# A change to a kernel

A Trainium2 kernel in raw Bass. Each change is traced through the code before it is run; then its result is given, and at the end why.

## The inputs

The reference program's inputs, by name, type and shape:

~~~text
L0_attn_x: float32 [16, 512, 128]
L0_attn_Wq: float32 [16, 64, 128]
L0_attn_bq: float32 [16, 64]
L0_attn_Wk: float32 [16, 64, 128]
L0_attn_bk: float32 [16, 64]
L0_attn_Wv: float32 [16, 64, 128]
L0_attn_bv: float32 [16, 64]
L0_attn_proj: float32 [1024, 128]
L0_ffn_W: float32 [128, 128]
L0_ffn_Wp: float32 [32, 128]
L0_ffn_bp: float32 [32]
L0_ffn_sim: float32 [32, 4]
L0_ffn_temp: float32 [1]
L0_ffn_Wd0: float32 [1, 128]
L0_ffn_Wu0: float32 [128, 1]
L0_ffn_Wd1: float32 [2, 128]
L0_ffn_Wu1: float32 [128, 2]
L0_ffn_Wd2: float32 [4, 128]
L0_ffn_Wu2: float32 [128, 4]
L0_ffn_Wd3: float32 [8, 128]
L0_ffn_Wu3: float32 [128, 8]
~~~

## The kernel

This version passes the check below. Parts that the changes do not touch are left out, as marked.

~~~python
from contextlib import ExitStack
import concourse.bass as bass
from concourse import mybir
F32 = mybir.dt.float32
F32R = mybir.dt.float32r
ALU = mybir.AluOpType
ACT = mybir.ActivationFunctionType
AX_X = mybir.AxisListType.X
P = 128
NBATCH, S, E = 16, 512, 128
H, DH = 16, 64
NPAIR = H // 2
NBLK = S // P
RANKS = (1, 2, 4, 8)
NEXP = len(RANKS)
RMAX = max(RANKS)
PROJ = 32
PARTS, PART = 3, NEXP * RMAX
GATED = PARTS * PART
NRD = PROJ + PART
LN_EPS = 1e-5
CLAMP_MAX = 4.605170185988092
L2_EPS = 1e-12
L2_EPS_SQ = 1e-24
INV_SCALE = 1.0 / DH ** 0.5
MASKED = -1e30
HUGE = 3e38
UNITS = NPAIR * NBLK
OCT = 8
NOCT = H // OCT
OCT_PAIRS = OCT // 2
OCT_STEPS = OCT_PAIRS * NBLK
ROWS = S // H
HALF = OCT * ROWS
LAG_T = 3
LAG_PV = (9, 9)
LAG_Z = 10
LAG_OUT = ((27, 31, 35, 39), (25, 27, 31, 35))
NROT = 4
JOBS = {}
LEAD = {"k": NBLK, "q": NBLK + 1}
# ... lines 42 to 47 left out
V_STEPS = (29, 30, 2, 6, 10, 14, 18, 22)
for _n, _s in enumerate(V_STEPS):
    JOBS[_s] = ("v", _n)
AHEAD = (25, 27, 28, 29, 30, 31)
FIRST_X, FIRST_Q, FIRST_K = 25, 27, 28
LATER = (29, 30, 31)
MOVED_STEPS = sorted(_s for _s in JOBS if JOBS[_s][0] in LEAD)
KEY_AHEAD = max(_s for _s in JOBS if JOBS[_s][0] == "k")
COPIES = {"q": 4, "k": 4}
HI_KINDS = ("q", "k", "xt")
STEP_ROUTER, STEP_GATED = 1, 17
STEP_EVAC, STEP_BASE, STEP_OUT, STEP_FINAL, STEP_LORA = 20, 24, 21, 21, 24
STEPS_STATS, STEP_AGGR, STEP_VAR = (5, 9), 13, 17
STEP_RSTD, STEP_CENTRE, STEP_SCALE = 18, 19, 21
STEP_XRES = 28
STEP_PRODUCTS, STEP_UNORM, STEP_EXPERTS = 3, 6, 11
R_CHAIN = 14
R_FIRST = 12
def bank_of(s):
    return s % 2
def evacuated(s):
    if s % NBLK == 1:
        return [s - 1, s]
    return [] if (s - 1) % NBLK == 1 else [s - 1]
def count_jobs(s, kinds=None):
    jobs = [j for j in JOBS if bank_of(j) == bank_of(s) and (kinds is None or JOBS[j][0] in kinds)]
    return len([j for j in jobs if j in AHEAD]) + len([j for j in jobs if j <= s]), len(jobs)
class Counts:
    def __init__(self, eng, b):
        self.eng, self.b, self.base = eng, b, {}
    def at(self, per_batch, k):
        if isinstance(self.b, int):
            return self.b * per_batch + k
        if per_batch not in self.base:
            self.base[per_batch] = self.eng.snap(self.b * per_batch)
        return self.base[per_batch] + k if k else self.base[per_batch]
    def fixed(self, value):
        if not isinstance(value, int):
            self.eng.compute_val(value)
        return value
    def head(self, s, h):
        return self.at(2 * UNITS, 2 * s + h + 1)
    def unit(self, s):
        return self.at(UNITS, s + 1)
    def values(self, p, h):
        return self.at(H, 2 * p + h + 1)
    def pair(self, p):
        return self.at(NPAIR, p + 1)
    def moved(self, p):
        per_pair = 16 * (COPIES["q"] + COPIES["k"])
        by_pool = 16 * 4 if p % 2 == 0 else 0
        return self.at(per_pair * NPAIR // 2, per_pair * (p // 2 + 1) - by_pool)
    def oct(self, o):
        return self.at(NOCT, o + 1)
    def job(self, s, back=0):
        n, per_batch = count_jobs(s)
        return self.at(per_batch, n - back * per_batch)
    def hi(self, s, back=0):
        n, per_batch = count_jobs(s, HI_KINDS)
        return self.at(per_batch, n - back * per_batch)
def due(s, lag, every, first, tail):
    n, rest = divmod(s - lag, every)
    return None if rest or (first and n < 0) or (tail and n >= 0) else n
def wait(eng, semaphore, value):
    if not isinstance(value, int) or value > 0:
        eng.wait_ge(semaphore, value)
def own(h):
    return slice(DH * h, DH * h + DH)
def other(h):
    return own(1 - h)
def width(s):
    return P * (s % NBLK + 1)
def build(nc, x, Wq, bq, Wk, bk, Wv, bv, proj, W, Wp, bp, sim, temp, Wd, Wu, out):
    with ExitStack() as ctx:
        def sb(name, shape, dt=F32):
            return ctx.enter_context(nc.sbuf_tensor(name, shape, dt))
        def psum(name):
            return ctx.enter_context(nc.psum_tensor(name, [P, S], F32))
        def sem(name):
            return ctx.enter_context(nc.semaphore(name))
        scores = [psum(f"scores{h}") for h in range(2)]
        ptp = [psum(f"ptp{h}") for h in range(2)]
        zp = psum("zp")
        outp = psum("outp")
        jobp = [psum(f"jobp{n}") for n in range(2)]
        parts = [(0, 0, zp), (1, 0, outp), (2, 0, zp), (0, 1, ptp[0]), (1, 1, ptp[1]), (2, 1, zp)]
        w_hi = [sb(f"w_hi{n}", [P, H * DH], F32R) for n in range(3)]
        w_lo = [sb(f"w_lo{n}", [P, H * DH], F32R) for n in range(3)]
        proj_hi = sb("proj_hi", [P, NPAIR, E], F32R)
        proj_lo = sb("proj_lo", [P, NPAIR, E], F32R)
        small_in = sb("small_in", [P, 3, P])
        bqk_in = sb("bqk_in", [2 * NPAIR, P])
        wt_hi = sb("wt_hi", [P, E], F32R)
        wt_lo = sb("wt_lo", [P, E], F32R)
        wrd = sb("wrd", [P, NRD])
        up_parts = sb("up_parts", [P, PARTS, PART], F32R)
        wut = sb("wut", [P, E], F32R)
        bvt = sb("bvt", [P, P])
        late_rows = sb("late_rows", [P, 1])
        bias_hi = sb("bias_hi", [P, E], F32R)
        bqk = sb("bqk", [P, 2 * NPAIR])
        bp_b = sb("bp_b", [P, PROJ])
        sim_b = sb("sim_b", [P, PROJ, NEXP])
        sim_sq = sb("sim_sq", [P, PROJ, NEXP])
        sim_unit = sb("sim_unit", [P, NEXP, PROJ])
        simn = sb("simn", [P, NEXP, PROJ])
        sim_norm = sb("sim_norm", [P, 4, NEXP])
        temp_b = sb("temp_b", [P, 1])
        temp_c = sb("temp_c", [P, 1])
        gate_scale = sb("gate_scale", [P, 1])
        ident = sb("ident", [P, P])
        mask = sb("mask", [P, S])
        power = sb("power", [P, 2, NBLK])
        xin = sb("xin", [P, NBLK, E])
        stats = sb("stats", [P, NBLK, 6])
        meanvar = sb("meanvar", [P, NBLK, 2])
        eps = sb("eps", [P, NBLK])
        var_eps = sb("var_eps", [P, NBLK])
        rstd = sb("rstd", [P, NBLK])
        xn = sb("xn", [P, NBLK, E])
# ... lines 168 to 173 left out
        osb = sb("osb", [P, NBLK, E])
        q_parts = sb("q_parts", [P, 2, 2, S], F32R)
        k_twice = sb("k_twice", [P, 2, 2, S], F32R)
        k_low = sb("k_low", [P, 2, 2, S], F32R)
        q_hi = sb("q_hi", [P, 2, S], F32R)
        q_lo = sb("q_lo", [P, 2, S], F32R)
        k_hi = sb("k_hi", [P, S], F32R)
        k_lo = sb("k_lo", [P, S], F32R)
        v_sb = sb("v_sb", [P, NBLK, H * DH])
        nmax = sb("nmax", [P, NROT, 2])
        den = sb("den", [P, NROT, 2])
        rden = sb("rden", [P, NROT, 2])
        prob = sb("prob", [P, NROT, 2, S])
        pt = sb("pt", [P, 2, 2, NBLK, S])
        w_in = [pt[:, n // 2, n % 2, 0:2, :].rearrange("p a (c e) -> p (a c) e", e=E) for n in range(3)]
# ... lines 189 to 200 left out
        row = sb("row", [P, 5, NBLK])
# ... lines 202 to 238 left out
        xn_ready = sem("xn_ready")
        s_ready = sem("s_ready")
        sm_ready = sem("sm_ready")
        p_ready = sem("p_ready")
        r_ready = sem("r_ready")
# ... lines 244 to 256 left out
        xq_lo_ready = sem("xq_lo_ready")
        own_copied = sem("own_copied")
        tiles_set = sem("tiles_set")
        job_hi = [sem(f"job_hi{n}") for n in range(2)]
# ... lines 261 to 270 left out
        def z_views(p):
            both = zp[:].rearrange("p (r c) -> p c r", c=NPAIR)
            o, n = p // OCT_PAIRS % 2, p % OCT_PAIRS
            high, low = (z[:, o, :, 2 * n:2 * n + 2, :].rearrange("p c h r -> p c (h r)") for z in (z_hi, z_lo))
            return high, both, low
        def evens_first(t):
            return t.rearrange("p (i q t) -> p i t q", q=P // 2, t=2)
        def by_parity(t):
            return t.rearrange("p (i t q) -> p i t q", q=P // 2, t=2)
# ... lines 280 to 282 left out
        def _(sp):
            def tok(t):
                return t.rearrange("(n p) e -> p n e", p=P)
            sp.dma_start(xin[:], tok(x[0])).then_inc(xin_loaded, 16)
            def load_weights(n, w):
                sp.dma_start(w_in[n], w.rearrange("(c a) d e -> (a d) c e", a=2)).then_inc(w_loaded[n], 16)
# ... lines 289 to 304 left out
            def rows(t, b):
                if isinstance(b, int):
                    return tok(t[b])
                return t[bass.ds(b, 1), :, :].rearrange("o (n p) e -> p (o n) e", p=P)
            def move(c, s):
# ... lines 310 to 312 left out
                for h in range(2):
                    if kind == "q":
                        sp.dma_start(q_parts[own(h), h, n % 2, :].bitcast(F32),
                                     q_hi[own(h), n % 2, :].bitcast(F32)).then_inc(moved, 16)
                    else:
                        for half in (own(h), other(h)):
                            sp.dma_start(k_twice[half, h, n % 2, :].bitcast(F32),
                                         k_hi[own(h), :].bitcast(F32)).then_inc(moved, 16)
                if kind == "q":
                    sp.wait_ge(job_done[bank], c.job(s))
                    for h in range(2):
                        sp.dma_start(q_parts[other(h), h, n % 2, :].bitcast(F32),
                                     q_lo[own(h), n % 2, :].bitcast(F32)).then_inc(moved, 16)
            def batch(b):
                c = Counts(sp, b)
                first, last = b == 0 if isinstance(b, int) else False, b is last_batch
                if not last:
                    sp.wait_ge(xn_ready, c.at(1, 1))
# ... lines 331 to 347 left out
            for h in range(2):
                sp.dma_start(q_parts[other(h), h, 0, :].bitcast(F32),
                             q_lo[own(h), 0, :].bitcast(F32)).then_inc(qk_moved[0], 16)
            for s in MOVED_STEPS:
# ... lines 352 to 363 left out
        def _(pool):
# ... lines 365 to 371 left out
            nc.gpsimd.memset(power[:, 1, :], 0.5).then_inc(zeroed, 1)
            nc.gpsimd.memset(mask[:], 0.0).then_inc(zeroed, 1)
            nc.gpsimd.memset(gated_parts[:].bitcast(F32), 0.0).then_inc(zeroed, 1)
            nc.gpsimd.memset(up_parts[:].bitcast(F32), 0.0).then_inc(zeroed, 1)
# ... lines 376 to 379 left out
            for odd in range(2):
                pool.wait_ge(consts_ready, 1 + odd)
                diagonal = mask[64 * odd:64 * odd + 64, S - P:S]
                nc.gpsimd.affine_select(out=diagonal, in_=diagonal, compare_op=ALU.is_ge, fill=MASKED,
                                        base=odd, pattern=[[-1, P]], channel_multiplier=2).then_inc(consts_ready, 1)
            def root(c):
                pool.wait_ge(var_ready, c.at(1, 2))
                nc.gpsimd.tensor_tensor(rstd[:], var_eps[:], power[:, 0, :], ALU.pow).then_inc(rstd_ready, 1)
            def centre(c):
                pool.wait_ge(var_ready, c.at(1, 2))
                nc.gpsimd.tensor_tensor(xn[:], xin[:], meanvar[:, :, 0:1].to_broadcast([P, NBLK, E]), ALU.subtract)\
                    .then_inc(ln_centred, 1)
            def scale_rows(c):
                pool.wait_ge(ln_centred, c.at(1, 1))
                pool.wait_ge(rstd_ready, c.at(1, 2))
                nc.gpsimd.tensor_tensor(xn[:], xn[:], rstd[:].unsqueeze(2).to_broadcast([P, NBLK, E]), ALU.mult)\
                    .then_inc(xn_ready, 1)
# ... lines 397 to 401 left out
            def rows_from(tile, step, base):
                nc.gpsimd.affine_select(out=tile, in_=tile, compare_op=ALU.is_ge, fill=0.0, base=base,
                                        pattern=[[step, tile.shape[1]]], channel_multiplier=-ROWS * step)\
                    .then_inc(heads_marked, 1)
# ... lines 406 to 410 left out
            pool.wait_ge(heads_marked, 3)
            def pad_low_keys(c, s, setup=False):
                n = JOBS[s][1]
                made = c.fixed(c.job(s))
                scaled = 0 if setup else c.fixed(c.head(s, 1))
                if not setup:
                    pool.wait_ge(pn_ready, scaled)
                pool.wait_ge(job_done[bank_of(s)], made)
                for h in range(2):
                    nc.gpsimd.tensor_copy(k_low[own(h), h, n % 2, :], k_lo[own(h), :].bitcast(F32))\
                        .then_inc(low_padded, 1)
                pool.wait_ge(low_padded, c.values(n + (NPAIR if s in AHEAD else 0), 1))
            setup = Counts(pool, -1)
            pool.wait_ge(job_hi[bank_of(FIRST_Q)], setup.hi(FIRST_Q))
            for h in range(2):
                nc.gpsimd.tensor_copy(q_parts[own(h), h, 0, :], q_hi[own(h), 0, :].bitcast(F32)).then_inc(own_copied, 1)
            pool.wait_ge(own_copied, 2)
            pool.wait_ge(job_hi[bank_of(FIRST_K)], setup.hi(FIRST_K))
            for h in range(2):
                nc.gpsimd.tensor_copy(k_twice[own(h), h, 0, :], k_hi[own(h), :].bitcast(F32)).then_inc(own_copied, 1)
            pool.wait_ge(own_copied, 4)
            pad_low_keys(setup, KEY_AHEAD, setup=True)
            nc.gpsimd.tensor_tensor(gated_t[:], token_heads[:, 0:S], token_heads[:, S:2 * S], ALU.add)\
                .then_inc(heads_marked, 1)
# ... lines 435 to 439 left out
            def sim_root():
                pool.wait_ge(simsq_ready, 1)
                nc.gpsimd.tensor_tensor(sim_norm[:, 1, :], sim_norm[:, 0, :], power[:, 1, 0:NEXP], ALU.pow)\
                    .then_inc(simnorm_ready, 1)
                pool.wait_ge(simnorm_ready, 1)
            def normalise(c, s):
                pool.wait_ge(r_ready, c.unit(s))
                for h in range(2):
                    part = prob[:, s % NROT, h, 0:width(s)]
                    scale = rden[:, s % NROT, h:h + 1].to_broadcast([P, width(s)])
                    nc.gpsimd.tensor_tensor(part, part, scale, ALU.mult).then_inc(pn_ready, 1)
            def batch(b, last):
                c = Counts(pool, b)
                for s in range(UNITS):
                    if s == STEP_UNORM:
                        squared = c.fixed(c.at(1, 1))
                        pool.wait_ge(consts_ready, 3)
                        pool.wait_ge(unorm_ready, squared)
# ... lines 458 to 478 left out
                    if s == STEP_SCALE and not last:
                        scale_rows(c)
            batch(0, False)
            for b in range(1, NBATCH - 1):
                batch(b, False)
            batch(NBATCH - 1, True)
        @block.scalar
        def _(act):
            def weights(k):
                n, half, bank = parts[k]
                act.wait_ge(wbank_ready, k + 1)
                nc.scalar.activation(w_hi[n][:, S * half:S * half + S], bank[:], ACT.Copy).then_inc(w_hi_ready, 1)
            def job(c, s, back=0):
# ... lines 492 to 504 left out
                elif kind == "k":
                    nc.scalar.activation(k_hi[:], jobp[bank][:], ACT.Identity,
                                         bias=bqk[:, NPAIR + n:NPAIR + n + 1]).then_inc(job_hi[bank], 1)
                else:
                    nc.scalar.activation(q_hi[:, n % 2, :], jobp[bank][:], ACT.Identity,
                                         bias=bqk[:, n:n + 1]).then_inc(job_hi[bank], 1)
            def evacuate_z(c, p):
                act.wait_ge(pv_ready, c.values(p, 1))
                if p % OCT_PAIRS == 0:
                    wait(act, o_ready, c.oct(p // OCT_PAIRS - 2))
                nc.scalar.activation(*z_views(p)[0:2], ACT.Copy).then_inc(z_hi_ready, 1)
            def evacuate_sum(c):
                act.wait_ge(o_ready, c.at(NOCT, 0))
                nc.scalar.activation(y_t[:], outp[:], ACT.Copy).then_inc(y_copied, 1)
            def exponentials(c, s):
                for h in range(2):
                    act.wait_ge(sm_ready, c.head(s, h))
                    part = prob[:, s % NROT, h, 0:width(s)]
                    nc.scalar.activation(part, part, ACT.Exp,
                                         bias=nmax[:, s % NROT, h:h + 1], scale=-1.0,
                                         accum_out=den[:, s % NROT, h:h + 1]).then_inc(p_ready, 1)
            def evacuate_pt(c, s):
                act.wait_ge(t_ready, c.head(s, 0))
                i, p = s % NBLK, s // NBLK
                if i == 0:
                    wait(act, pv_ready, c.values(p - 2, 0))
                src = ptp[0][:, 0:width(s)].rearrange("p (j q) -> p j q", q=P)
                nc.scalar.activation(pt[:, p % 2, 0, 0:i + 1, P * i:P * i + P], src, ACT.Copy)\
                    .then_inc(pt_ready[0], 1)
# ... lines 534 to 542 left out
            act.wait_ge(job_ready[bank_of(FIRST_X)], setup.job(FIRST_X))
            nc.scalar.activation(by_parity(xq_hi[:]), evens_first(scores[0][:]), ACT.Copy).then_inc(xq_hi_ready, 1)
            nc.scalar.activation(xt[:], scores[0][:], ACT.Copy).then_inc(xt_ready, 1)
            nc.scalar.activation(xt_hi[:], scores[0][:], ACT.Copy).then_inc(job_hi[bank_of(FIRST_X)], 1)
            weights(1)
            act.wait_ge(bqk_ready, 1)
# ... lines 549 to 551 left out
            for h in range(2):
                act.dma_start(k_twice[other(h), h, 0, :].bitcast(F32),
                              k_hi[own(h), :].bitcast(F32)).then_inc(qk_moved[0], 16)
            weights(2)
            weights(3)
            weights(4)
            def gate_factor():
                act.wait_ge(temp_ready, 1)
                nc.scalar.activation(gate_scale[:], temp_c[:], ACT.Exp).then_inc(gate_scale_ready, 1)
            def step(c, s, first=False, last=False, tail=False):
                p = due(s, LAG_Z, NBLK, first, tail)
                if p is not None:
                    evacuate_z(c, p)
                if not tail:
                    if s - 1 in evacuated(s) and s - 1 in JOBS and not (last and s - 1 in AHEAD):
                        job(c, s - 1)
                    if s == 0 and not first:
                        job(c, UNITS - 1, back=1)
                    if s == STEP_EXPERTS:
                        act.wait_ge(lg_ready, c.at(1, 1))
                        nc.scalar.activation(lg[:, 3, :, :], lg[:, 2, :, :], ACT.Exp).then_inc(lg_exp, 1)
                unit = due(s, LAG_T, 1, first, tail)
                if unit is not None:
                    evacuate_pt(c, unit)
                if s == STEP_EVAC and not first:
                    evacuate_sum(c)
                if not tail:
                    exponentials(c, s)
                    if s in evacuated(s) and s in JOBS and not (last and s in AHEAD):
                        job(c, s)
            def batch(b, first, last):
                c = Counts(act, b)
                for s in range(UNITS):
                    step(c, s, first, last)
                    if first and s == 0:
                        for js in LATER:
                            job(setup, js)
                        weights(5)
                    if first and s == 1:
                        gate_factor()
            batch(0, True, False)
            for b in range(1, NBATCH - 1):
                batch(b, False, False)
            batch(NBATCH - 1, False, True)
            c = Counts(act, NBATCH)
            def evacuate_half(o):
                act.wait_ge(o_ready, c.oct(o - NOCT))
                cols = slice(HALF * o, HALF * (o + 1))
                nc.scalar.activation(y_t[:, cols], outp[:, cols], ACT.Copy).then_inc(y_copied, 1)
            evacuate_pt(c, -3)
            evacuate_z(c, -2)
# ... lines 603 to 608 left out
        def _(dve):
            def statistics(c, half):
                dve.wait_ge(xin_loaded, c.at(16, 32))
                for n in range(2 * half, 2 * half + 2):
                    last = nc.vector.bn_stats(stats[:, n, :], xin[:, n, :])
                if half == 1:
                    last.then_inc(ln_chain, 1)
            def aggregates(c):
                dve.wait_ge(ln_chain, c.at(2, 3))
                nc.vector.memset(eps[:], LN_EPS)
                for n in range(NBLK):
                    last = nc.vector.bn_aggr(meanvar[:, n, :], stats[:, n, :])
                last.then_inc(ln_chain, 1)
            def variances(c):
                dve.wait_ge(ln_chain, c.at(2, 4))
                nc.vector.tensor_tensor(var_eps[:], meanvar[:, :, 1], eps[:], ALU.add).then_inc(var_ready, 1)
            def job(c, s, back=0):
# ... lines 626 to 635 left out
                if kind in HI_KINDS:
                    dve.wait_ge(job_hi[bank], c.hi(s, back))
                else:
                    dve.wait_ge(job_ready[bank], c.job(s, back))
                if kind == "k":
# ... lines 641 to 643 left out
                elif kind == "q":
                    done = nc.vector.scalar_tensor_tensor(
                        out=q_lo[:, n % 2, :], in0=src[:], scalar=bqk[:, n:n + 1],
                        in1=q_hi[:, n % 2, :].bitcast(F32), op0=ALU.add, op1=ALU.subtract)
                elif kind == "xt":
                    done = nc.vector.tensor_tensor(xt_lo[:], xt[:], xt_hi[:].bitcast(F32), ALU.subtract)
                elif kind == "router":
# ... lines 651 to 653 left out
                    done = nc.vector.tensor_copy(dn[:], rd[:, :, PROJ:NRD])
                else:
                    done = nc.vector.tensor_copy(gated_t[0:GATED, :], src[0:GATED, :])
                done.then_inc(job_done[bank], 1)
            nc.vector.memset(k_low[:].bitcast(F32), 0.0).then_inc(tiles_set, 1)
            nc.vector.memset(token_heads, 1.0).then_inc(tiles_set, 1)
            before = Counts(dve, -1)
# ... lines 661 to 670 left out
            def link(ins):
                links[0] += 1
                ins.then_inc(setup_chain, 1)
                dve.wait_ge(setup_chain, links[0])
            def weights(k):
                n, half, bank = parts[k]
                dve.wait_ge(w_hi_ready, k + 1)
                cols = slice(S * half, S * half + S)
                nc.vector.tensor_tensor(w_lo[n][:, cols], bank[:], w_hi[n][:, cols].bitcast(F32),
                                        ALU.subtract).then_inc(w_lo_ready, 1)
            weights(0)
# ... lines 682 to 684 left out
            weights(1)
            job(before, FIRST_Q)
            job(before, FIRST_K)
            dve.wait_ge(small_bank_ready, 1)
            nc.vector.tensor_copy(wrd[:], scores[1][:, P:P + NRD]).then_inc(small_ready, 1)
            link(nc.vector.tensor_copy(wt_hi[:], scores[1][:, 0:P]))
            nc.vector.tensor_tensor(wt_lo[:], scores[1][:, 0:P], wt_hi[:].bitcast(F32), ALU.subtract)\
                .then_inc(small_ready, 1)
            nc.vector.tensor_scalar(bvt[:], scores[1][:, 3 * P:4 * P], INV_SCALE, None, ALU.mult).then_inc(small_ready, 1)
            weights(2)
            def similarities():
                dve.wait_ge(sim_loaded, 32)
                nc.vector.tensor_scalar(temp_c[:], temp_b[:], CLAMP_MAX, None, ALU.min).then_inc(temp_ready, 1)
                link(nc.vector.tensor_tensor(sim_sq[:], sim_b[:], sim_b[:], ALU.mult))
                nc.vector.tensor_reduce(sim_norm[:, 0, :], sim_sq[:].rearrange("p a b -> p b a"), AX_X, ALU.add)\
                    .then_inc(simsq_ready, 1)
            def experts_up():
                dve.wait_ge(small_loaded, 16 * n_small)
                dve.wait_ge(zeroed, 9 + NEXP)
                up = small_in[:, 2, 0:PART]
                nc.vector.tensor_copy(up_parts[:, 0, :], up)
                link(nc.vector.tensor_copy(up_parts[:, 1, :], up))
                nc.vector.tensor_tensor(up_parts[:, 2, :], up, up_parts[:, 0, :].bitcast(F32), ALU.subtract)\
                    .then_inc(up_ready, 1)
            def similar_units():
                dve.wait_ge(simnorm_ready, 1)
                link(nc.vector.tensor_scalar(sim_norm[:, 2, :], sim_norm[:, 1, :], L2_EPS, None, ALU.max))
                link(nc.vector.reciprocal(sim_norm[:, 3, :], sim_norm[:, 2, :]))
                link(nc.vector.tensor_tensor(sim_unit[:], sim_b[:].rearrange("p a b -> p b a"),
                                             sim_norm[:, 3, :].unsqueeze(2).to_broadcast([P, NEXP, PROJ]), ALU.mult))
                dve.wait_ge(gate_scale_ready, 1)
                nc.vector.tensor_scalar(simn[:], sim_unit[:], gate_scale[:, 0:1], None, ALU.mult).then_inc(simn_ready, 1)
            def value_bias():
                dve.wait_ge(proj_split, 2)
                dve.wait_ge(bias_bank_ready, 1)
                nc.vector.tensor_copy(wut[0:GATED, :], outp[0:GATED, 2 * P:3 * P]).then_inc(small_ready, 1)
                dve.wait_ge(heads_marked, 4)
                link(nc.vector.tensor_copy(bias_hi[GATED:P, :], outp[GATED:P, 0:E]))
                link(nc.vector.scalar_tensor_tensor(
                    out=wut[GATED:P, :], in0=bias_hi[GATED:P, :].bitcast(F32), scalar=late_rows[GATED:P, 0:1],
                    in1=outp[GATED:P, 0:E], op0=ALU.mult, op1=ALU.add))
            def reciprocals(c, s):
                dve.wait_ge(p_ready, c.head(s, 1))
                nc.vector.reciprocal(rden[:, s % NROT, :], den[:, s % NROT, :]).then_inc(r_ready, 1)
            def maximum(c, s):
                cols = width(s)
                for h in range(2):
                    scored, turned = c.fixed(c.head(s, h)), c.fixed(c.head(s - NROT, h))
                    dve.wait_ge(consts_ready, 3)
                    dve.wait_ge(s_ready, scored)
                    wait(dve, t_ready, turned)
                    nc.vector.tensor_tensor_reduce(
                        out=prob[:, s % NROT, h, 0:cols], in0=scores[h][:, 0:cols], in1=mask[:, S - cols:S],
                        scale=-INV_SCALE, scalar=HUGE, op0=ALU.add, op1=ALU.min,
                        accum_out=nmax[:, s % NROT, h:h + 1]).then_inc(sm_ready, 1)
            def evacuate_pt(c, s):
                dve.wait_ge(t_ready, c.head(s, 1))
                i, p = s % NBLK, s // NBLK
                if i == 0:
                    wait(dve, pv_ready, c.values(p - 2, 1))
                src = ptp[1][:, 0:width(s)].rearrange("p (j q) -> p j q", q=P)
                nc.vector.tensor_copy(pt[:, p % 2, 1, 0:i + 1, P * i:P * i + P], src).then_inc(pt_ready[1], 1)
            def low_z(c, p):
                dve.wait_ge(z_hi_ready, c.pair(p))
                high, both, low = z_views(p)
                nc.vector.tensor_tensor(low, both, high.bitcast(F32), ALU.subtract).then_inc(z_ready, 1)
            def final(c):
                dve.wait_ge(y_ready, c.at(1, 0))
                dve.wait_ge(xres_loaded, c.at(16, 0))
                nc.vector.tensor_tensor(osb[:].rearrange("p n e -> p (n e)"), jobp[bank_of(STEP_OUT)][:],
                                        xres[:].rearrange("p n e -> p (n e)"), ALU.add).then_inc(final_ready, 1)
            def router(c, t):
                def prior(n):
                    dve.wait_ge(r_chain, c.at(R_CHAIN, n))
                def over_experts(m):
                    return m.unsqueeze(2).to_broadcast([P, NBLK, NEXP])
                t -= R_FIRST
                logits, shifted, exps, weights, chosen, ranked, first, routed = (lg[:, n, :, :] for n in range(1, 9))
                if t == 0:
                    dve.wait_ge(products_ready, c.at(1, 1))
                    nc.vector.tensor_reduce(unorm[:, 0, :], usq[:], AX_X, ALU.add).then_inc(unorm_ready, 1)
                    nc.vector.tensor_reduce(lg[:, 0, :, :], uprod[:], AX_X, ALU.add).then_inc(r_chain, 1)
                if t == 6:
                    dve.wait_ge(unorm_root, c.at(1, 1))
                    prior(1)
                    nc.vector.tensor_tensor(logits, lg[:, 0, :, :], over_experts(unorm[:, 2, :]), ALU.mult)\
                        .then_inc(r_chain, 1)
                if t == 6:
                    prior(2)
                    nc.vector.tensor_reduce(row[:, 0, :], logits, AX_X, ALU.max).then_inc(r_chain, 1)
                if t == 7:
                    prior(3)
                    nc.vector.tensor_tensor(shifted, logits, over_experts(row[:, 0, :]), ALU.subtract)\
                        .then_inc(lg_ready, 1)
                if t == 13:
                    dve.wait_ge(lg_exp, c.at(1, 1))
                    nc.vector.tensor_reduce(row[:, 1, :], exps, AX_X, ALU.add).then_inc(r_chain, 1)
                if t == 13:
                    prior(4)
                    nc.vector.reciprocal(row[:, 2, :], row[:, 1, :]).then_inc(r_chain, 1)
# ... lines 785 to 817 left out
                if t == 19:
                    prior(14)
                    nc.vector.tensor_tensor(gated_parts[:, :, 1, :], gated[:],
                                            gated_parts[:, :, 0, :].bitcast(F32), ALU.subtract)\
                        .then_inc(gated_ready, 1)
            def step(c, s, first=False, last=False, tail=False):
                if not tail:
                    maximum(c, s)
                    router(c, 2 * s)
                unit = due(s, 1, 1, first, tail)
                if unit is not None:
                    reciprocals(c, unit)
                unit = due(s, LAG_T, 1, first, tail)
                if unit is not None:
                    evacuate_pt(c, unit)
                p = due(s, LAG_Z, NBLK, first, tail)
                if p is not None:
                    low_z(c, p)
                if s == STEP_FINAL and not first:
                    final(c)
                if tail:
                    return
                if s == 0 and not first:
                    job(c, UNITS - 1, back=1)
                for js in evacuated(s):
                    if js in JOBS and not (last and js in AHEAD):
                        job(c, js)
                if s in STEPS_STATS and not last:
                    statistics(c, STEPS_STATS.index(s))
                if s == STEP_AGGR and not last:
                    aggregates(c)
                if s == STEP_VAR and not last:
                    variances(c)
                router(c, 2 * s + 1)
            def batch(b, first, last):
                c = Counts(dve, b)
                for s in range(UNITS):
# ... lines 855 to 866 left out
                    if first and s == 3:
                        value_bias()
            batch(0, True, False)
            for b in range(1, NBATCH - 1):
                batch(b, False, False)
            batch(NBATCH - 1, False, True)
            c = Counts(dve, NBATCH)
            def final_half(o):
                dve.wait_ge(y_ready, NBATCH + o)
                dve.wait_ge(xres_loaded, c.at(16, 0))
                cols = slice(HALF * o, HALF * (o + 1))
                nc.vector.tensor_tensor(osb[:].rearrange("p n e -> p (n e)")[:, cols], jobp[o][:, cols],
                                        xres[:].rearrange("p n e -> p (n e)")[:, cols], ALU.add).then_inc(final_ready, 1)
            reciprocals(c, -1)
            evacuate_pt(c, -3)
# ... lines 882 to 886 left out
            final_half(1)
        @block.tensor
        def _(pe):
            def job(c, s):
# ... lines 891 to 893 left out
                if s == STEP_OUT + 2:
                    wait(pe, final_ready, c.at(1, 0))
                wait(pe, job_done[bank], c.job(s) - 1)
                if kind in ("q", "k"):
                    w = 0 if kind == "q" else 1
                    cols = slice(P * n, P * n + P)
                    high, low = (xq_hi, xq_lo) if kind == "q" else (xt_hi, xt_lo)
                    for a, m in ((w_hi, high), (w_hi, low), (w_lo, high)):
                        done = nc.tensor.matmul(dst[:], a[w][:, cols], m[:], start=a is w_hi and m is high,
                                                stop=a is w_lo)
                elif kind == "v":
                    cols, keys = slice(S * (n // NBLK), S * (n // NBLK) + S), slice(P * (n % NBLK), P * (n % NBLK) + P)
                    for a, m in ((xt_hi, w_hi), (xt_hi, w_lo), (xt_lo, w_hi)):
                        done = nc.tensor.matmul(dst[:], a[:, keys], m[2][:, cols], start=a is xt_hi and m is w_hi,
                                                stop=a is xt_lo)
                elif kind == "xt":
                    pe.wait_ge(xn_ready, c.at(1, 2))
                    for i in range(NBLK):
                        done = nc.tensor.transpose(dst[:, P * i:P * i + P], xn[:, i, :], ident[:])
                elif kind == "router":
                    pe.wait_ge(small_ready, 1)
                    for i in range(NBLK):
                        done = nc.tensor.matmul(dst[:, NRD * i:NRD * i + NRD], xt[:, P * i:P * i + P], wrd[:],
                                                start=True, stop=True)
                else:
                    pe.wait_ge(gated_ready, c.at(1, 1))
                    for i in range(NBLK):
                        done = nc.tensor.transpose(dst[0:PARTS * PART, P * i:P * i + P],
                                                   gated_parts[:, i, :, :].rearrange("p a b -> p (a b)").bitcast(F32),
                                                   ident[:])
                done.then_inc(job_ready[bank], 1)
            def weights(k):
                n, half, bank = parts[k]
                pe.wait_ge(w_loaded[n], 16)
                if k in (2, 5):
                    pe.wait_ge(w_lo_ready, 1 if k == 2 else 3)
                for j in range(4):
                    done = nc.tensor.transpose(bank[:, P * j:P * j + P], w_in[n][:, 4 * half + j, :], ident[:])
                done.then_inc(wbank_ready, 1)
            setup = Counts(pe, -1)
            pe.wait_ge(consts_ready, 1)
            weights(0)
            pe.wait_ge(xn_ready, 1)
            for i in range(NBLK):
                done = nc.tensor.transpose(scores[0][:, P * i:P * i + P], xn[:, i, :], ident[:])
            done.then_inc(job_ready[bank_of(FIRST_X)], 1)
            pe.wait_ge(bqk_loaded, 32)
            nc.tensor.transpose(jobp[0][:, 0:2 * NPAIR], bqk_in[:], ident[0:2 * NPAIR, 0:2 * NPAIR])\
                .then_inc(bqk_bank_ready, 1)
            weights(1)
            pe.wait_ge(w_hi_ready, 1)
            pe.wait_ge(xq_hi_ready, 1)
            nc.tensor.matmul(jobp[bank_of(FIRST_Q)][:], w_hi[0][:, 0:P], xq_hi[:], start=True, stop=False)
            pe.wait_ge(w_lo_ready, 1)
            nc.tensor.matmul(jobp[bank_of(FIRST_Q)][:], w_lo[0][:, 0:P], xq_hi[:], start=False, stop=False)
            pe.wait_ge(xq_lo_ready, 1)
            nc.tensor.matmul(jobp[bank_of(FIRST_Q)][:], w_hi[0][:, 0:P], xq_lo[:], start=False, stop=True)\
                .then_inc(job_ready[bank_of(FIRST_Q)], 1)
            pe.wait_ge(bqk_ready, 1)
            pe.wait_ge(w_hi_ready, 2)
            pe.wait_ge(job_hi[bank_of(FIRST_X)], setup.hi(FIRST_X))
            nc.tensor.matmul(jobp[bank_of(FIRST_K)][:], w_hi[1][:, 0:P], xt_hi[:], start=True, stop=False)
            pe.wait_ge(job_done[bank_of(FIRST_X)], setup.job(FIRST_X))
            nc.tensor.matmul(jobp[bank_of(FIRST_K)][:], w_hi[1][:, 0:P], xt_lo[:], start=False, stop=False)
            pe.wait_ge(w_lo_ready, 2)
            nc.tensor.matmul(jobp[bank_of(FIRST_K)][:], w_lo[1][:, 0:P], xt_hi[:], start=False, stop=True)\
                .then_inc(job_ready[bank_of(FIRST_K)], 1)
            pe.wait_ge(small_loaded, 16 * n_small)
            nc.tensor.transpose(scores[1][:, 0:P], small_in[:, 0, :], ident[:])
            nc.tensor.transpose(scores[1][:, P:P + NRD], small_in[0:NRD, 1, :], ident[0:NRD, 0:NRD])
            pe.wait_ge(bv_loaded, 64)
            nc.tensor.transpose(scores[1][:, 3 * P:4 * P], bv_rows, ident[:]).then_inc(small_bank_ready, 1)
            weights(2)
            weights(3)
            weights(4)
            pe.wait_ge(small_ready, 3)
            def later():
                pe.wait_ge(w_lo_ready, 3)
                for s in LATER:
                    job(setup, s)
            def value_bias():
                pe.wait_ge(up_ready, 1)
                nc.tensor.transpose(outp[0:PARTS * PART, 2 * P:3 * P],
                                    up_parts[:].rearrange("p a b -> p (a b)").bitcast(F32), ident[:])
                pe.wait_ge(proj_loaded, 16)
                for n in range(NPAIR):
                    done = nc.tensor.matmul(outp[:, 0:E], bvt[:], projs[:, n, :], start=n == 0, stop=n == NPAIR - 1)
                done.then_inc(bias_bank_ready, 1)
            def score(c, s):
                i, p = s % NBLK, s // NBLK
                if i == 0:
                    pe.wait_ge(own_copied, 4)
                    pe.wait_ge(qk_moved[p % 2], c.moved(p))
                    pe.wait_ge(low_padded, c.values(p, 1))
                queries = slice(P * i, P * i + P)
                for h in range(2):
                    wait(pe, sm_ready, c.head(s - 1, h))
                    nc.tensor.matmul(scores[h][:, 0:width(s)], q_parts[:, h, p % 2, queries],
                                     k_twice[:, h, p % 2, 0:width(s)], start=True, stop=False)
                    nc.tensor.matmul(scores[h][:, 0:width(s)], q_parts[:, h, p % 2, queries],
                                     k_low[:, h, p % 2, 0:width(s)], start=False, stop=True).then_inc(s_ready, 1)
            def transpose(c, s):
                for h in range(2):
                    pe.wait_ge(pn_ready, c.head(s, h))
                    wait(pe, pt_ready[h], c.unit(s - 1))
                    for j in range(s % NBLK + 1):
                        done = nc.tensor.transpose(ptp[h][:, P * j:P * j + P], prob[:, s % NROT, h, P * j:P * j + P],
                                                   ident[:])
                    done.then_inc(t_ready, 1)
            def values(c, p, h):
                pe.wait_ge(pt_ready[h], c.unit(NBLK * p + NBLK - 1))
                if h == 0:
                    wait(pe, z_ready, c.pair(p - 1))
                if h == 0 and p in (0, NPAIR // 2):
                    for bank in range(2):
                        made = [js for js in V_STEPS[:4] if js not in AHEAD] if p == 0 else V_STEPS[4:]
                        made = [js for js in made if bank_of(js) == bank]
                        if made:
                            pe.wait_ge(job_done[bank], c.job(max(made)))
                col = DH * (2 * (p % NPAIR) + h)
                z0 = S // 2 * h
                for j in reversed(range(NBLK)):
                    for odd in range(2):
                        seen = pt[:, p % 2, h, j, :].rearrange("p (i t q) -> p i t q", t=2, q=P // 2)[:, j:, odd, :]
                        done = nc.tensor.matmul(zp[DH * odd:DH * odd + DH, z0 + P // 2 * j:z0 + S // 2],
                                                v_sb[:, j, col:col + DH], seen, start=j == NBLK - 1, stop=j == 0,
                                                skip_group_check=True)
                done.then_inc(pv_ready, 1)
            def project(c, o, quarter):
                pe.wait_ge(z_ready, c.pair(OCT_PAIRS * (o + 1) - 1))
                pe.wait_ge(proj_split, 2)
                cols = OCT * ROWS * (o % NOCT)
                for n in range(NPAIR // 4 * quarter, NPAIR // 4 * (quarter + 1)):
                    for a, m in ((proj_hi, z_hi), (proj_hi, z_lo), (proj_lo, z_hi)):
                        done = nc.tensor.matmul(outp[:, cols:cols + OCT * ROWS], a[:, n, :], m[:, o % 2, n, :, :],
                                                start=False, stop=False, skip_group_check=True)
                if quarter == 3:
                    done.then_inc(o_ready, 1)
            def base(c):
                wait(pe, y_copied, c.at(1, 0))
                for a, m in ((wt_hi, xt_hi), (wt_hi, xt_lo), (wt_lo, xt_hi)):
                    nc.tensor.matmul(outp[:], a[:], m[:], start=a is wt_hi and m is xt_hi, stop=False,
                                     skip_group_check=True)
            def lora(c):
                pe.wait_ge(job_done[bank_of(STEP_GATED)], c.job(STEP_GATED))
                nc.tensor.matmul(outp[:], wut[:], gated_t[:], start=False, stop=False, skip_group_check=True)
            def transpose_sum(c, tail):
                bank = bank_of(STEP_OUT)
                if not tail:
                    pe.wait_ge(job_done[bank], c.job(STEP_OUT))
                pe.wait_ge(y_copied, c.at(1, 0))
                for i in range(NBLK):
                    cols = slice(P * i, P * i + P)
                    done = nc.tensor.transpose(jobp[bank][:, cols], y_t[:, cols], ident[:])
                done.then_inc(y_ready, 1)
            def step(c, s, first=False, last=False, tail=False):
                if not tail:
                    score(c, s)
                if first and s == 0:
                    later()
                unit = due(s, LAG_T, 1, first, tail)
                if first and unit == 0:
                    pe.wait_ge(w_lo_ready, 5)
                if unit is not None:
                    transpose(c, unit)
                if not tail and s in JOBS and not (last and s in AHEAD):
                    job(c, s)
                if s == STEP_OUT and not first:
                    transpose_sum(c, tail)
                for h in range(2):
                    p = due(s, LAG_PV[h], NBLK, first, tail)
                    if p is not None:
                        values(c, p, h)
                for o in range(NOCT):
                    for quarter in range(4):
                        n = due(s, OCT_STEPS * o + LAG_OUT[o][quarter], UNITS, first, tail)
                        if n is not None:
                            project(c, NOCT * n + o, quarter)
                if tail:
                    return
                if s == STEP_BASE:
                    base(c)
                if s == STEP_LORA:
                    lora(c)
            def batch(b, first, last):
                c = Counts(pe, b)
                for s in range(UNITS):
                    step(c, s, first, last)
                    if first and s == 1:
                        weights(5)
                    if first and s == 2:
                        value_bias()
            batch(0, True, False)
            for b in range(1, NBATCH - 1):
                batch(b, False, False)
            batch(NBATCH - 1, False, True)
            c = Counts(pe, NBATCH)
            def transpose_half(o):
                pe.wait_ge(y_copied, NBATCH + o)
                for i in range(NBLK // NOCT * o, NBLK // NOCT * (o + 1)):
                    cols = slice(P * i, P * i + P)
                    done = nc.tensor.transpose(jobp[o][:, cols], y_t[:, cols], ident[:])
                done.then_inc(y_ready, 1)
            def project_last():
                terms = [(proj_hi, z_hi, n) for n in range(NPAIR)] + [(proj_lo, z_hi, n) for n in range(NPAIR)]
                terms += [(proj_hi, z_lo, n) for n in range(NPAIR)]
                pe.wait_ge(z_hi_ready, c.pair(-1))
                for k, (a, m, n) in enumerate(terms):
                    if k == 2 * NPAIR:
                        pe.wait_ge(z_ready, c.pair(-1))
                    done = nc.tensor.matmul(outp[:, HALF:2 * HALF], a[:, n, :], m[:, 1, n, :, :],
                                            start=False, stop=False, skip_group_check=True)
                done.then_inc(o_ready, 1)
            transpose(c, -3)
# ... lines 1108 to 1118 left out
_INS = ["x", "Wq", "bq", "Wk", "bk", "Wv", "bv", "proj"]
_FFN = ["W", "Wp", "bp", "sim", "temp"]
_NAMES = ([f"L0_attn_{n}" for n in _INS] + [f"L0_ffn_{n}" for n in _FFN]
          + [f"L0_ffn_Wd{n}" for n in range(NEXP)] + [f"L0_ffn_Wu{n}" for n in range(NEXP)])
def kernel(**inputs):
# ... lines 1124 to 1126 left out
    from concourse.bass_utils import run_bass_kernel_spmd as _run
    nc = _bacc.Bacc("TRN2", target_bir_lowering=False, num_devices=1)
    arrays, args = {}, []
    for name in _NAMES:
        a = _np.ascontiguousarray(inputs[name])
        arrays[f"in_{name}_dram"] = a
        args.append(nc.dram_tensor(f"in_{name}_dram", a.shape, _mybir.dt.from_np(a.dtype), kind="ExternalInput").ap())
    out = nc.dram_tensor("out_0_dram", (NBATCH, S, E), F32, kind="ExternalOutput").ap()
# ... lines 1135 to 1138 left out
~~~

## The check

Each version is built for the chip and then run in the instruction-level simulator with its race detector on. The run must end, and the outputs must be finite and agree with the reference within bounds. A version can fail by a data race, a semaphore race, a deadlock, NaN or inf, wrong values, a read of memory that it has not written, or a refusal by the build. The simulator fills memory that was never written with NaN and refuses most reads of bytes that still belong to an earlier tile.

## Change 1, to the kernel above

~~~diff
--- before.py
+++ after.py
@@ -117,6 +117,8 @@
     return own(1 - h)
 def width(s):
     return P * (s % NBLK + 1)
+def place(s, h):
+    return (0, P * h) if s % NBLK == 0 else (h, 0)
 def build(nc, x, Wq, bq, Wk, bk, Wv, bv, proj, W, Wp, bp, sim, temp, Wd, Wu, out):
     with ExitStack() as ctx:
         def sb(name, shape, dt=F32):
@@ -729,12 +731,13 @@
             def maximum(c, s):
                 cols = width(s)
                 for h in range(2):
+                    bank, first_col = place(s, h)
                     scored, turned = c.fixed(c.head(s, h)), c.fixed(c.head(s - NROT, h))
                     dve.wait_ge(consts_ready, 3)
                     dve.wait_ge(s_ready, scored)
                     wait(dve, t_ready, turned)
                     nc.vector.tensor_tensor_reduce(
-                        out=prob[:, s % NROT, h, 0:cols], in0=scores[h][:, 0:cols], in1=mask[:, S - cols:S],
+                        out=prob[:, s % NROT, h, 0:cols], in0=scores[bank][:, first_col:first_col + cols], in1=mask[:, S - cols:S],
                         scale=-INV_SCALE, scalar=HUGE, op0=ALU.add, op1=ALU.min,
                         accum_out=nmax[:, s % NROT, h:h + 1]).then_inc(sm_ready, 1)
             def evacuate_pt(c, s):
@@ -979,15 +982,27 @@
                 for n in range(NPAIR):
                     done = nc.tensor.matmul(outp[:, 0:E], bvt[:], projs[:, n, :], start=n == 0, stop=n == NPAIR - 1)
                 done.then_inc(bias_bank_ready, 1)
-            def score(c, s):
+            def first_scores(c, s):
+                p = s // NBLK
+                wait(pe, sm_ready, c.head(s - 1, 0))
+                nc.tensor.matmul(scores[0][:, 0:2 * P].rearrange("p (h k) -> p h k", k=P), q_hi[:, p % 2, 0:P],
+                                 k_low[:, :, p % 2, 0:P], start=True, stop=False, skip_group_check=True)
+                for h in range(2):
+                    nc.tensor.matmul(scores[0][:, P * h:P * h + P], q_parts[:, h, p % 2, 0:P],
+                                     k_twice[:, h, p % 2, 0:P], start=False, stop=True,
+                                     skip_group_check=True).then_inc(s_ready, 1)
+            def score(c, s, first):
                 i, p = s % NBLK, s // NBLK
                 if i == 0:
-                    pe.wait_ge(own_copied, 4)
+                    if first and p == 0:
+                        pe.wait_ge(own_copied, 4)
                     pe.wait_ge(qk_moved[p % 2], c.moved(p))
                     pe.wait_ge(low_padded, c.values(p, 1))
+                    first_scores(c, s)
+                    return
                 queries = slice(P * i, P * i + P)
                 for h in range(2):
-                    wait(pe, sm_ready, c.head(s - 1, h))
+                    wait(pe, sm_ready, c.head(s - 1, 1 if i == 1 else h))
                     nc.tensor.matmul(scores[h][:, 0:width(s)], q_parts[:, h, p % 2, queries],
                                      k_twice[:, h, p % 2, 0:width(s)], start=True, stop=False)
                     nc.tensor.matmul(scores[h][:, 0:width(s)], q_parts[:, h, p % 2, queries],
@@ -1048,7 +1063,7 @@
                 done.then_inc(y_ready, 1)
             def step(c, s, first=False, last=False, tail=False):
                 if not tail:
-                    score(c, s)
+                    score(c, s, first)
                 if first and s == 0:
                     later()
                 unit = due(s, LAG_T, 1, first, tail)
~~~

### Trace

1. Hunks in order.
 - `place(s, h)` is new. At `s % NBLK == 0` it gives bank 0 and column `P * h`, otherwise bank `h` and column 0.
 - `maximum` reads `scores[bank][:, first_col:first_col + cols]`. Its waits on `s_ready` and `t_ready` and its increment of `sm_ready` stay.
 - `first_scores` is new on PE. It reads `q_hi`, `k_low`, `q_parts` and `k_twice`, writes `scores[0][:, 0:256]` with three matmuls, and increments `s_ready` twice.
 - `score` takes `first`, waits for `own_copied` only in batch 0 at pair 0, calls `first_scores` at i = 0, and at i = 1 waits for `head(s - 1, 1)` for both heads.
 - `step` passes `first`.

2. Is the arithmetic of the new first unit the same? Before, head h summed `q_parts[:, h]` times `k_twice[:, h]` and `q_parts[:, h]` times `k_low[:, h]`. `k_low` is zeroed by `nc.vector.memset(k_low[:].bitcast(F32), 0.0)`, and Pool writes only `k_low[own(h), h, n % 2, :]`. The rows `other(h)` therefore stay zero and contribute nothing. On rows `own(h)`, `q_parts` holds `q_hi`, so `q_hi` over all 128 rows against `k_low[:, h]` gives the same product per head. The value is unchanged apart from summation order.

3. Shapes and legality. The stationary operand `q_hi[:, p % 2, 0:P]` is [128, 128] in F32R. The moving operand `k_low[:, :, p % 2, 0:P]` is [128, 2, 128] in F32R, which is 256 columns. The output view is [128, 2, 128], contiguous, and takes 1 KiB of a 2 KiB bank. Partitions come from dim 0 in every operand. This closes.

4. Accumulation bits. The first matmul has `start=True`, clears bank 0's bits and then sets them for columns 0 to 255. The two later matmuls have `start=False` and add on columns 0:128 and 128:256. The Trainium skill (PSUM) says that a matmul without `first_mm` accumulates where the bit is set. Both heads therefore add correctly. At i = 1 a new `start=True` resets the bank, and the previous values are needed no longer once both maxima have run.

5. Is `q_hi` written before PE reads it? At s = 0 of batch 0, `own_copied` ≥ 4 follows Pool's wait on `job_hi` for FIRST_Q, so slot 0 is written. At pair 1, `qk_moved[1]` at `c.moved(1)` counts DMAs whose source is `q_hi[own(h), n % 2, :]`. SP's wait on `job_hi` in `move` lies in omitted lines, but the `q_lo` moves visibly wait for `job_done`, and DVE reaches that only after `job_hi`. This closes for later pairs too.

6. Can ACT overwrite `q_hi` under PE's new read? `LEAD["q"]` is 5, and FIRST_Q = 27 = 32 - 5 agrees with q job n at step 4n - 5 (the table's own lines are omitted). Pair 0 is read at s = 0. Slot 0 is rewritten by job q of pair 2 at step 3. PE issues that job's matmuls after the unit 0 matmuls, and the Trainium skill (TensorE) says matmuls complete in program order. For pair 6 the read is at 24 and the rewrite comes from job 27. For pair 7 the read is at 28 and the rewrite from job 31. The rewrite by ACT follows the job's matmuls, so the slots are safe.

7. Does the narrower `own_copied` wait lose anything? The semaphore reaches 4 in setup and PE's queue has already passed it at unit 0. Later units sit behind that wait in PE's order. Nothing is lost.

8. Reuse of the banks between units. At s = 4, `first_scores` waits for `c.head(3, 0)` = 8 - 1 = 7, the head 0 maximum of unit 3, which read bank 0. Head 1 of unit 3 reads bank 1, which `first_scores` does not touch. At s = 5 both heads wait for `c.head(4, 1)` = 10, so both readers of bank 0 in unit 4 are done, and the head 1 reader of unit 3 as well. At s = 0 in batch 0 the wait value is -1 and is skipped. Bank 0's setup readers include ACT's three copies, and PE waited for `job_hi[bank_of(FIRST_X)]` after them. Units 28 and 31 in a middle batch follow the same arithmetic.

9. Is any loop of waits created? `first_scores` needs only an earlier unit's `sm_ready`. `maximum` needs `s_ready` of its own unit. There are still two increments per unit, so unit s ends at 2s + 2 in batch 0. No cycle is formed.

10. What separates DVE's read of head 0 from PE's write of head 1 within unit 4p? Take s = 0. PE issues the joint matmul on `scores[0][:, 0:256]`, then the h = 0 matmul on `scores[0][:, 0:128]` with `.then_inc(s_ready, 1)`, then the h = 1 matmul on `scores[0][:, 128:256]`. No wait stands between the last two. DVE's head 0 turn waits for `s_ready` ≥ `c.head(0, 0)` = 1, which the h = 0 matmul alone satisfies. `place(0, 0)` is (0, 0), so DVE then reads `scores[0][:, 0:128]` over all 128 partitions.

11. Does another wait of DVE cover it? `consts_ready` ≥ 3 concerns setup. `t_ready` at `c.head(s - NROT, h)` concerns four units earlier; at s = 4 it is `head(0, 0)` = 1. Neither depends on the h = 1 matmul of unit s. In the other direction, the h = 1 matmul does not wait for `sm_ready` of unit s head 0. The two accesses are unordered both ways.

12. Disjoint columns do not make this safe. The Trainium skill (PSUM) says that two engines on one bank and 32-partition quadrant at once raise `PSUM_COLLISION`, even with disjoint columns, and that guarding must go by bank × quadrant. Before the change, head 0 was in bank `scores[0]` and head 1 in `scores[1]`, so an increment per head was enough. Now it is not. The same pair recurs at every s divisible by 4: at s = 16, DVE passes at 33 while head 1's matmul owes 34, and at s = 28 it passes at 57 while 58 is owed.

13. The head 1 read at `place(s, 1)` = (0, 128) waits for `c.head(s, 1)`, after which all three matmuls are complete. PE's next write there waits for the maximum. That half is clean.

14. Weighing. Values, bits, shapes, `q_hi` lifetime and semaphore counts all hold. The fault is the unordered PE write and DVE read in one PSUM bank, present from the first unit on. It follows from the increment on the h = 0 matmul of `first_scores` and can be met at once. The remaining doubt is whether DVE's wake-up lands after the short h = 1 matmul and whether a conflict on disjoint columns is reported. The expected outcome is a data race report for the bank.

Verdict before the run: it fails with a data race (chance of passing: 17 in 100).

### Result

The version failed with a data race.

~~~text
PsumBankConflict: PSUM bank conflict (core 0): DVE READ(scores0) and the earlier PE WRITE(scores0) both use PSUM bank 0, partitions 0-31, and nothing orders them: the earlier instruction is PE instruction #37 and engine DVE is only synchronized with PE instructions through #36.
Prior Instruction I-16584 :  PE Matmult out=[dt.float32@scores0_set+128:[[512, 128], [1, 128]]] in=[dt.float32r@k_twice_set+1024:[[2048, 128], [1, 128]], dt.float32r@q_parts_set+1024:[[2048, 128], [1, 128]]] start_tensor_calc=False stop_tensor_calc=True tile_size=(128, 128) tile_position=(0, 0)  update:S[s_ready]++1
Current Instruction I-8504 : DVE TENSOR_TENSOR_REDUCE_ADD_MIN wait:S[s_ready]>=1 out=[dt.float32@prob_set:[[4096, 128], [1, 128]], dt.float32@nmax_set:[[8, 128], [1, 1]]] in=[dt.float32@scores0_set:[[512, 128], [1, 128]], dt.float32@mask_set+384:[[512, 128], [1, 128]], 300000000000000000000000000000000000000, -0.125] isa_opcode=174 verify=True op_name=TENSOR_TENSOR_REDUCE_ADD_MIN rd1_en=True subdim=0 shape=CustomDveShape.TTSS imm2=0.0 row=1 perf_max=0 stateful=False 
~~~

## Trying a fix

Step 10 already found it: the head 0 TENSOR_TENSOR_REDUCE_ADD_MIN waits for `S[s_ready]>=1`, which orders DVE with PE only through #36, while PE #37, writing `scores0_set+128` with its own `S[s_ready]++1`, is head 1's matmul in the same bank 0.

~~~diff
--- before.py
+++ after.py
@@ -733,5 +733,6 @@
                 for h in range(2):
                     bank, first_col = place(s, h)
-                    scored, turned = c.fixed(c.head(s, h)), c.fixed(c.head(s - NROT, h))
+                    scored = c.fixed(c.head(s, 1 if s % NBLK == 0 else h))
+                    turned = c.fixed(c.head(s - NROT, h))
                     dve.wait_ge(consts_ready, 3)
                     dve.wait_ge(s_ready, scored)
~~~

At unit 0 both maxima now wait for 2, and at s = 4 for 10, so all three matmuls into bank 0 precede either read. No PE wait stands between the two increments, so no cycle arises. PE's next write to bank 0 waits for `c.head(s - 1, 1)`, after both maxima. The combined layout and the two increments stay. What remains is a fault that the early stop hid, perhaps around the new `q_hi` read, whose ordering rests partly on omitted SP lines. Chance of passing: 89 in 100.

The patched version passed the check.

The run confirms that waiting for head 1's count clears the conflict and that no second fault shows in the simulator; the patched version was not run on a chip. The patch cures the fault. It gives up the overlap of head 0's maximum with head 1's matmul in units with `s % NBLK == 0`, which the shared bank rules out anyway.

## Why change 1 failed

The rule is the PSUM bank rule of the Trainium skill: two engines in one bank and 32-partition quadrant need an order between them, even on disjoint columns.

In the starting kernel one increment per head was enough, because head 1 wrote `scores[1]` while DVE read head 0 from `scores[0]`.

A chip would be exposed too: the Trainium skill says an overlap raises `PSUM_COLLISION` and mostly corrupts colliding reads. Whether these two instructions overlap on a chip was not run.

The trace in hindsight. The verdict before the run was right, and for the real cause. Steps 10 to 12 decided it. Steps 7, 8 and 13 also hold.

Step 6 rested on the left-out job table and on the left-out waits of ACT's `job`. Step 5 relied in part on the left-out lines of `move`. The patched version keeps the new `q_hi` read and passed, so the check found no race there.

The first result settles step 14's doubt about reporting: the conflict on disjoint columns is reported. Whether the wake-up would come late enough on a chip stays open.

To carry over. When outputs that had separate PSUM banks are packed into one, check that the reader of the first part is ordered with every matmul that writes that bank in the same 32-partition quadrants: either the reader waits for the matmul, or the matmul waits for the reader. The increment of one part does not cover the matmuls issued after it.
